# Wave-rotated AdaLN block followed by a token-routed eight-expert mixture

A Trainium2 kernel in raw Bass, and a series of changes to it. Each change is traced through the code, then its result is given.

The kernel runs 32 batches of 128 tokens as eight groups of four through a rotated linear map, a conditioned adapter, normalisation and routing logits; PE does the products in eight PSUM banks while Activation, DVE and Pool evacuate, normalise and pick experts. Pool scatters each token's row of `payload` (normalised values, x1 and a token id) into the DRAM tensor `expert_rows`, where each expert owns a region of `PITCH` rows, and pad DMAs fill the 128 rows after each expert's last token. SP then loads 39 tiles of 128 rows through three slots; PE, Activation and DVE run the two-layer expert on each tile, and Pool stores every row to `out` by its id, dropping padding rows by a bounds check. Every engine has one in-order program, and named semaphores with running counts order the engines against each other. The banks are reused between phases, for example `bank[1]` as `ps_h` and `ps_hi` and `bank[2]` as `ps_z` and `ps_t`.

## The kernel

This version passes the check below. Parts that the changes do not touch are left out, as marked.

~~~python
from contextlib import ExitStack
import concourse.bass as bass
from concourse import mybir
P = 128
BATCHES = 32
TOKENS = BATCHES * P
EXPERTS = 8
PROFILES = 8
FF = 512
CHUNKS = FF // P
BOTH_HALVES = 6
RES = 6
IDS = 12
BEHIND = 6
CATCH_UP = (15, 21, 27)
ADDED_EARLY = 4
GB = 4
GROUPS = BATCHES // GB
GN = GB * P
PART = 2 * GB
PITCH = TOKENS + P
DUMMY = EXPERTS * PITCH
TILES = TOKENS // P + EXPERTS - 1
SOONER = 4
SOON = SOONER * GB - EXPERTS + 1
LATER = TILES - SOON
ROW = 260
ID = 2 * P
NO_TOKEN = float(1 << 20)
CW = 260
ROTS = 3
EP = EXPERTS + P
FOLDS = 2 * PROFILES
PER_BANK = 3
FOLD_STEPS = -(-FOLDS // PER_BANK)
PX1 = EXPERTS + P
PID = EXPERTS + 2 * P
PROW = EXPERTS + ROW
EB = FF + CHUNKS
EW = EB + P
EPS = 1e-5
F32 = mybir.dt.float32
I32 = mybir.dt.int32
BF16 = mybir.dt.bfloat16
ALU = mybir.AluOpType
ACT = mybir.ActivationFunctionType
AX = mybir.AxisListType
TWO_PI_A, TWO_PI_B, TWO_PI_C = 6.28125, 0.0019340515136718750, 1.2556659146e-06
PI_DOWN = 3.1415925
SP, PE, DVE = mybir.EngineType.SP, mybir.EngineType.PE, mybir.EngineType.DVE
ROUND = 1.5 * 2.0 ** 23
def adaln_moe(nc, xT, w0, bias0, waves, prof, cond, wr, br, w1, w2, b2, out):
    rows_d = nc.dram_tensor("expert_rows", (DUMMY + P, ROW), F32).ap()
    out_rows = out.rearrange("b s d -> (b s) d")
    with ExitStack() as ctx:
        def sb(name, shape, dt=F32):
            return ctx.enter_context(nc.sbuf_tensor(name, shape, dt))
        def sem(name):
            return ctx.enter_context(nc.semaphore(name))
# ... lines 60 to 123 left out
        esum = sb("esum", [1, TILES])
        pad_row = sb("pad_row", [1, EXPERTS], I32)
        tile_e = sb("tile_e", [1, TILES], I32)
        tile_r = sb("tile_r", [1, TILES], I32)
        rows = sb("rows", [P, 3, ROW])
        ids = sb("ids", [P, IDS], I32)
        zero_i = sb("zero_i", [P, 1], I32)
        tileT = sb("tileT", [P, 3, P])
        stage = sb("stage", [P, 3, EW])
        hT = sb("hT", [P, 3, FF])
        resid = sb("resid", [P, 3, P])
        res = sb("res", [P, RES, P])
        bank = [ctx.enter_context(nc.psum_tensor(f"bank{i}", [P, GN], F32)) for i in range(8)]
        ps_u, ps_h, ps_z, ps_y, ps_r = bank[0], bank[1], bank[2], bank[3], bank[7]
        ps_yr = bank[4]
        ps_xn = [bank[b][:, i * EP:(i + 1) * EP] for b in (5, 6) for i in range(GB // 2)]
        ps_fold = (bank[5], bank[4], bank[6])
        ps_x1 = ps_u
        ps_pre = ps_r[:, 64:64 + GB * EXPERTS]
        ps_cnt = ps_r[:, 128:128 + EXPERTS]
        ps_t = bank[2]
        ps_lo, ps_hi = bank[0], bank[1]
        ps_out = (bank[4], bank[6], bank[5])
        d_w0 = sem("d_w0")
        d_trig = sem("d_trig")
        d_prof = sem("d_prof")
        d_small = sem("d_small")
        d_x = [sem(f"d_x{g}") for g in range(GROUPS)]
        d_cond = [sem(f"d_cond{g}") for g in range(GROUPS)]
        d_experts = sem("d_experts")
        d_scatter = sem("d_scatter")
        d_late = sem("d_late")
        d_pads = sem("d_pads")
        d_dummy = sem("d_dummy")
        d_rows = [sem(f"d_rows{k}") for k in range(3)]
        d_res = [sem(f"d_res{k}") for k in range(RES)]
        s_const = sem("s_const")
        s_t1 = sem("s_t1")
        s_t1c = sem("s_t1c")
# ... lines 163 to 218 left out
        PICKS = 4
        N_CONST = 18
        N_ALL = N_CONST + 1
        block = ctx.enter_context(nc.Block(no_gpsimd_drain=True))
        def loaded(engine, table, first, high, n=3):
            at = slice(first, first + n) if isinstance(first, int) else bass.ds(first, n)
            return nc.values_load_multi_w_load_instructions(
                table[0:1, at], engines=(engine,), min_val=0, max_val=high,
                skip_runtime_bounds_check_because="the table's values are in this range as they are made")[1]
        def cols(b):
            return slice(b % GB * P, b % GB * P + P)
        def in_turn(lags):
            for t in range(min(lags.values()), GROUPS + max(lags.values())):
                for stage_name, lag in lags.items():
                    if 0 <= t - lag < GROUPS:
                        yield stage_name, t - lag
        @block.sync
        def _(sp):
            sp.dma_start(waves_s[:, :], waves).then_inc(d_trig, 16)
            sp.dma_start(prof_s[:, :], prof.rearrange("(a n) -> a n", a=1)).then_inc(d_prof, 16)
            sp.dma_start(x1T[:, 0, :], xT[:, 0:GN]).then_inc(d_x[0], 16)
            sp.dma_start(x1T[:, 1, :], xT[:, GN:2 * GN]).then_inc(d_x[1], 16)
            sp.wait_ge(d_prof, 16)
            for g in range(GROUPS):
                profiles = nc.values_load_multi_w_load_instructions(
# ... lines 244 to 247 left out
                if g + 2 < GROUPS:
                    sp.dma_start(x1T[:, g + 2, :], xT[:, (g + 2) * GN:(g + 3) * GN]).then_inc(d_x[g + 2], 16)
            sp.dma_start(w1_s[:, :, 0:EB], w1).then_inc(d_experts, 16)
            sp.dma_start(w1_s[:, :, EB:EW], b2.partition_broadcast(P)).then_inc(d_experts, 16)
            sp.dma_start(w2_s[:, :, :, :], w2).then_inc(d_experts, 16)
            def load_rows(k, r):
                sp.dma_start(rows[:, k, :], rows_d[bass.ds(r, P), :]).then_inc(d_rows[k], 16)
            sp.wait_ge(s_tiles, 1)
            starts = loaded(SP, tile_r, 0, DUMMY)
            sp.wait_ge(d_scatter, 16 * SOONER * GB)
            for t in range(3):
                load_rows(t, starts[t])
            def slot_free(tiles_done):
                sp.wait_ge(s_tT, tiles_done)
                sp.wait_ge(s_taken, tiles_done)
                sp.wait_ge(s_resid, tiles_done)
            starts = loaded(SP, tile_r, 3, DUMMY)
            for k in range(3):
                slot_free(k + 1)
                load_rows(k, starts[k])
            starts = loaded(SP, tile_r, 6, DUMMY)
            for k in range(3):
                slot_free(k + 4)
                load_rows(k, starts[k])
                if k == 0:
                    sp.wait_ge(s_padrow, 1)
                    ends = loaded(SP, pad_row, 0, DUMMY - P, EXPERTS)
                for e in range(0, 4) if k == 0 else range(4, EXPERTS) if k == 1 else ():
                    sp.dma_start(rows_d[bass.ds(ends[e], P), :], pad[:, :]).then_inc(d_pads, 16)
            def load_more(first, last):
                with sp.Fori(first, last) as j:
                    starts = loaded(SP, tile_r, j * 3 + 3, DUMMY)
                    for k in range(3):
                        slot_free(j * 3 + (k + 1))
                        load_rows(k, starts[k])
            sp.wait_ge(s_tiles, 2)
            sp.wait_ge(d_late, 16 * (BATCHES - SOONER * GB))
            sp.wait_ge(d_pads, 16 * EXPERTS)
            sp.wait_ge(d_dummy, 16)
            load_more(SOON // 3 - 1, TILES // 3 - 1)
        @block.gpsimd
        def _(pool):
            pool.memset(ident, 0.0).then_inc(s_const, 1)
            pool.memset(swap[:, :], 0.0).then_inc(s_const, 1)
            pool.memset(pad[:, :], 0.0).then_inc(s_const, 1)
            pool.memset(before[:, :], 1.0).then_inc(s_const, 1)
            pool.memset(ones_b[:, :], 1.0).then_inc(s_const, 1)
            pool.memset(neg_half[:, :], -0.5).then_inc(s_const, 1)
            pool.wait_ge(s_const, 6)
            pool.affine_select(out=ident, in_=ident, compare_op=ALU.not_equal, fill=1.0, base=0,
                               pattern=[[-1, P]], channel_multiplier=1).then_inc(s_const, 1)
            pairs = swap[:, :].rearrange("p (f two) -> p f two", two=2)
            pool.affine_select(out=pairs[:, :, 0], in_=pairs[:, :, 0], compare_op=ALU.not_equal, fill=-1.0,
                               base=-1, pattern=[[-2, P // 2]], channel_multiplier=1).then_inc(s_const, 1)
            pool.affine_select(out=pairs[:, :, 1], in_=pairs[:, :, 1], compare_op=ALU.not_equal, fill=1.0,
                               base=0, pattern=[[-2, P // 2]], channel_multiplier=1).then_inc(s_const, 1)
            def amplitudes(part):
                at = slice(part * PART, (part + 1) * PART)
                pool.tensor_tensor(amp_t[:, at], amp_s.broadcast_to((P, PART)), delta_s[:, at], ALU.pow)\
                    .then_inc(s_amp, 1)
# ... lines 308 to 312 left out
            def routing_constants():
                pool.affine_select(out=before[:, :], in_=before[:, :], compare_op=ALU.is_gt, fill=0.0, base=0,
                                   pattern=[[1, P]], channel_multiplier=-1).then_inc(s_const, 1)
                pool.memset(pad[:, ID:ID + 1].bitcast(I32), int(NO_TOKEN)).then_inc(s_const, 1)
                pool.iota(falling[:, :, :], pattern=[[0, GB], [-1, EXPERTS]], base=EXPERTS, channel_multiplier=0,
                          allow_small_or_imprecise_dtypes=True).then_inc(s_const, 1)
                pool.iota(area[:, :], pattern=[[PITCH, EXPERTS]], base=0, channel_multiplier=0,
                          allow_small_or_imprecise_dtypes=True).then_inc(s_const, 1)
                pool.iota(tau[:, :], pattern=[[1, TILES]], base=0, channel_multiplier=0,
                          allow_small_or_imprecise_dtypes=True).then_inc(s_const, 1)
                pool.iota(tau128[:, :], pattern=[[P, TILES]], base=0, channel_multiplier=0,
                          allow_small_or_imprecise_dtypes=True).then_inc(s_const, 1)
                pool.memset(payload[:, :, PID:PROW], 0.0).then_inc(s_const, 1)
                pool.memset(ones_8[:, :], 1.0).then_inc(s_const, 1)
                pool.memset(zero_i[:, :], 0).then_inc(s_const, 1)
                pool.wait_ge(s_const, N_CONST)
                pool.iota(payload[:, :, PID].bitcast(I32), pattern=[[P, BATCHES]], base=0, channel_multiplier=1)\
                    .then_inc(s_const, 1)
                pool.dma_start(rows_d[DUMMY:DUMMY + P, :], pad[:, :]).then_inc(d_dummy, 16)
            def add_x(g):
                pool.wait_ge(s_tanh, g + 1)
                pool.wait_ge(s_u, g + 1)
                pool.tensor_tensor(x1T[:, g, :], x1T[:, g, :], tanh_s[:, g % 2, :], ALU.add).then_inc(s_x1T, 1)
            def deviation(g):
                pool.wait_ge(s_var, g + 1)
                pool.tensor_tensor(rstd[:, g % 2, :], vareps[:, g % 2, :], neg_half[:, :], ALU.pow)\
                    .then_inc(s_rstd, 1)
            def scatter(g, batches=range(GB)):
                pool.wait_ge(s_slot, g + 1)
                pool.wait_ge(s_xn, g + 1)
                pool.wait_ge(s_x1c, g + 1)
                pool.wait_ge(s_const, N_ALL)
                for b in (g * GB + i for i in batches):
                    pool.indirect_dma_start(
                        out=rows_d, out_offset=bass.IndirectOffsetOnAxis(ap=slot[:, b:b + 1], axis=0),
                        in_=payload[:, b, EXPERTS:], in_offset=None)\
                        .then_inc(d_scatter if g < SOONER else d_late, 16)
            last_token = pool.to_reg(TOKENS - 1)
            def take_ids(k, i, arrivals):
                pool.wait_ge(d_rows[k], arrivals)
                pool.tensor_tensor(ids[:, i:i + 1], rows[:, k, ID:ID + 1].bitcast(I32), zero_i[:, :], ALU.add)\
                    .then_inc(s_taken, 1)
            def store(k, i):
                pool.indirect_dma_start(
                    out=out_rows, out_offset=bass.IndirectOffsetOnAxis(ap=ids[:, i:i + 1], axis=0),
                    in_=res[:, k, :], in_offset=None, bounds_check=last_token, oob_is_err=False)\
                    .then_inc(d_res[k], 16)
# ... lines 360 to 373 left out
            def take(t):
                take_ids(t % 3, t % IDS, 16 * (t // 3 + 1))
            def store_tile(t):
                pool.wait_ge(s_res, t + 1)
                pool.wait_ge(s_taken, t + 1)
                store(t % RES, t % IDS)
# ... lines 380 to 397 left out
        def _(act):
            act.dma_start(w0_s[:, :, :], w0).then_inc(d_w0, 16)
            act.wait_ge(s_const, 6)
            nc.scalar.activation(warm[:, 0:1], neg_half[:, 0:1], ACT.Sin)
            act.dma_start(bias0_s[:, :], bias0.rearrange("(p a) -> p a", a=1)).then_inc(d_small, 16)
            act.dma_start(wr_s, wr).then_inc(d_small, 16)
            act.dma_start(gain_s[:, :, :], cond[:, :, 2 * P + 2:2 * P + 4].rearrange("p d c -> d p c")).then_inc(d_small, 16)
            act.dma_start(br_s[:, :], br.partition_broadcast(P)).then_inc(d_small, 16)
            act.wait_ge(s_t1, 1)
            nc.scalar.activation(t1[:, :], ps_u[:, 0:P], ACT.Copy).then_inc(s_t1c, 1)
            act.wait_ge(s_wp, 1)
            nc.scalar.activation(wp[:, :], ps_h[:, 0:P], ACT.Copy).then_inc(s_wpc, 1)
            act.wait_ge(s_chain, 6)
            nc.scalar.activation(sin_t, red, ACT.Sin).then_inc(s_sin, 1)
            nc.scalar.activation(cos_t, cosr, ACT.Sin).then_inc(s_sin, 1)
            nc.scalar.activation(warm[:, 1:2], cosr[:, 0:1], ACT.Tanh)
            def cos_part(g):
                act.wait_ge(s_cs, 2 * (g * GB // PART + 1))
                if g >= ROTS:
                    act.wait_ge(s_rot, GB * (g - ROTS + 1))
                for i in range(GB):
                    op = nc.scalar.activation(rot_c[:, g % ROTS, i, :], ident, ACT.Copy,
                                              scale=cs[:, 0, g * GB + i:g * GB + i + 1])
                op.then_inc(s_rotc, 1)
            def copy_u(g):
                act.wait_ge(s_u, g + 1)
                if g >= 2:
                    act.wait_ge(s_h, g - 1)
                nc.scalar.activation(u[:, g % 2, :], ps_u[:, :], ACT.Copy).then_inc(s_uc, 1)
            def tanh(g):
                act.wait_ge(s_h, g + 1)
                if g >= 2:
                    act.wait_ge(s_x1T, g - 1)
                nc.scalar.activation(tanh_s[:, g % 2, :], ps_h[:, :], ACT.Tanh, bias=bias0_s[:, 0:1])\
                    .then_inc(s_tanh, 1)
            def copy_x1(g):
                act.wait_ge(s_x1, g + 1)
                nc.scalar.activation(payload[:, g * GB:(g + 1) * GB, PX1:PID],
                                     ps_x1[:, :].rearrange("p (b d) -> p b d", b=GB), ACT.Copy).then_inc(s_x1c, 1)
            def relu_z(g):
                act.wait_ge(s_z, g + 1)
                if g >= 2:
                    act.wait_ge(s_y, g - 1)
                for b in range(g * GB, g * GB + GB):
                    op = nc.scalar.activation(zT[:, g % 2, cols(b)], ps_z[:, cols(b)], ACT.Relu,
                                              bias=cond_s[:, b, 2 * P:2 * P + 1])
                op.then_inc(s_zc, 1)
            def copy_fold(k):
                n = min(PER_BANK, FOLDS - PER_BANK * k)
                act.wait_ge(s_fold, k + 1)
                nc.scalar.activation(fold[:, PER_BANK * k:PER_BANK * k + n, :].rearrange("p n c -> p (n c)"),
                                     ps_fold[k % 3][:, 0:n * EP], ACT.Copy).then_inc(s_foldc, 1)
            def copy_tile(k, tiles_done):
                act.wait_ge(s_tT, tiles_done)
                nc.scalar.activation(tileT[:, k, :], ps_t[:, k * P:(k + 1) * P], ACT.Copy).then_inc(s_tTc, 1)
            def relu_lo(k, tiles_done):
                act.wait_ge(s_hlo, tiles_done)
                for c in range(CHUNKS // 2):
                    op = nc.scalar.activation(hT[:, k, c * P:(c + 1) * P], ps_lo[:, c * P:(c + 1) * P],
                                              ACT.Relu, bias=stage[:, k, FF + c:FF + c + 1])
                op.then_inc(s_hloc, 1)
            def relu_all(t):
                act.wait_ge(s_hhi, t + 1)
                for c in range(CHUNKS // 2, CHUNKS):
                    op = nc.scalar.activation(hT[:, t % 3, c * P:(c + 1) * P], ps_hi[:, c * P:(c + 1) * P],
                                              ACT.Relu, bias=stage[:, t % 3, FF + c:FF + c + 1])
                op.then_inc(s_hhic, 1)
            act.wait_ge(d_small, 64)
            for stage_name, g in in_turn({"u": 0, "cos": -1, "tanh": 0, "z": 1, "x1": 1}):
                if stage_name == "z":
                    act.wait_ge(d_cond[g], 16 * GB)
                if (stage_name, g) != ("cos", 0):
                    {"u": copy_u, "tanh": tanh, "x1": copy_x1, "z": relu_z, "cos": cos_part}[stage_name](g)
                if (stage_name, g) == ("x1", 0):
                    for k in range(3):
                        copy_fold(k)
                if (stage_name, g) == ("tanh", 2):
                    for k in range(3, FOLD_STEPS):
                        copy_fold(k)
            act.wait_ge(s_tiles, 1)
            act.wait_ge(d_experts, 48)
            for t, e in enumerate(loaded(mybir.EngineType.Activation, tile_e, 0, EXPERTS - 1)):
                nc.scalar.activation(stage[:, t, :], w1_s[:, bass.ds(e, 1), :].rearrange("p a f -> p (a f)"),
                                     ACT.Copy).then_inc(s_stage, 1)
            copy_tile(0, 1)
            for t in range(BOTH_HALVES):
                relu_lo(t % 3, t + 1)
                relu_all(t)
                copy_tile((t + 1) % 3, t + 2)
            for t in range(BOTH_HALVES, BOTH_HALVES + 2):
                relu_lo(t % 3, t + 1)
                copy_tile((t + 1) % 3, t + 2)
            with act.Fori(BOTH_HALVES // 3, TILES // 3 - 1) as j:
                for k in range(3):
                    relu_lo((k + 2) % 3, j * 3 + (k + 3))
                    copy_tile(k, j * 3 + (k + 4))
            relu_lo((TILES - 1) % 3, TILES)
        @block.tensor
        def _(pe):
            def keep_clock(bank_free, n):
                for _ in range(n):
                    nc.tensor.matmul(bank_free[:, 0:P], ones_b[:, :], ones_b[:, :], start=True, stop=True)
            pe.wait_ge(s_const, 6)
            keep_clock(ps_z, 24)
            pe.wait_ge(d_w0, 16)
            nc.tensor.matmul(ps_u[:, 0:P], w0_s[:, 1, :], w0_s[:, 2, :], start=True, stop=True).then_inc(s_t1, 1)
            keep_clock(ps_z, 4)
            pe.wait_ge(s_t1c, 1)
            nc.tensor.matmul(ps_h[:, 0:P], w0_s[:, 0, :], t1[:, :], start=True, stop=True).then_inc(s_wp, 1)
            keep_clock(ps_z, 6)
            pe.wait_ge(s_wpc, 1)
            pe.wait_ge(s_const, 9)
            def mul_w(g):
                pe.wait_ge(d_x[g], 16)
                if g >= 1:
                    pe.wait_ge(s_uc, g)
                if g >= 2:
                    pe.wait_ge(s_x1c, g - 1)
                for i in range(GB):
                    op = nc.tensor.matmul(ps_u[:, i * P:(i + 1) * P], x1T[:, g, i * P:(i + 1) * P], wp[:, :],
                                          start=True, stop=True)
                op.then_inc(s_u, 1)
            def rotate(g):
                pe.wait_ge(s_uc, g + 1)
                pe.wait_ge(s_rot, GB * (g + 1))
                if g >= 1:
                    pe.wait_ge(s_tanh, g)
                for i in range(GB):
                    op = nc.tensor.matmul(ps_h[:, i * P:(i + 1) * P], u[:, g % 2, i * P:(i + 1) * P],
                                          rot[:, g % ROTS, i, :], start=True, stop=True)
                op.then_inc(s_h, 1)
            def turn_x1(g):
                pe.wait_ge(s_x1T, g + 1)
                if g >= 1:
                    pe.wait_ge(s_x1c, g)
                pe.wait_ge(s_uc, min(g + 2, GROUPS))
                for i in range(GB):
                    op = nc.tensor.transpose(ps_x1[:, i * P:(i + 1) * P], x1T[:, g, i * P:(i + 1) * P], ident)
                op.then_inc(s_x1, 1)
            def down(g):
                pe.wait_ge(d_cond[g], 16 * GB)
                pe.wait_ge(s_x1T, g + 1)
                if g >= 1:
                    pe.wait_ge(s_zc, g)
                for b in range(g * GB, g * GB + GB):
                    op = nc.tensor.matmul(ps_z[:, cols(b)], cond_s[:, b, 0:P], x1T[:, g, cols(b)],
                                          start=True, stop=True)
                op.then_inc(s_z, 1)
            def up(g):
                pe.wait_ge(s_zc, g + 1)
                if g >= 1:
                    pe.wait_ge(s_yc, GB * g)
                for b in range(g * GB, g * GB + GB):
                    op = nc.tensor.matmul(ps_y[:, cols(b)], cond_s[:, b, P:2 * P], zT[:, g % 2, cols(b)],
                                          start=True, stop=True)
                op.then_inc(s_y, 1)
            def turn_y(g):
                pe.wait_ge(s_yc, GB * (g + 1))
                if g == 0:
                    pe.wait_ge(s_foldc, FOLD_STEPS)
                if g >= 1:
                    pe.wait_ge(s_stats, GB * g)
                for i in range(GB):
                    op = nc.tensor.transpose(ps_yr[:, i * P:(i + 1) * P], yT[:, g % 2, i * P:(i + 1) * P],
                                             ident)
                op.then_inc(s_yr, 1)
            def fold_profiles(k):
                pe.wait_ge(s_centre, 2)
                pe.wait_ge(s_scaled, min(PER_BANK * (k + 1) - 1, FOLDS - 1) // GB + 1)
                if k >= 3:
                    pe.wait_ge(s_foldc, k - 2)
                for i, p in enumerate(range(PER_BANK * k, min(PER_BANK * (k + 1), FOLDS))):
                    op = nc.tensor.matmul(ps_fold[k % 3][:, i * EP:(i + 1) * EP],
                                          centre[:, :] if p < PROFILES else ones_f[:, :],
                                          scaled[:, p, :], start=True, stop=True)
                op.then_inc(s_fold, 1)
            def centred(g):
                pe.wait_ge(s_yc, GB * (g + 1))
                if g == 0:
                    pe.wait_ge(d_prof, 16)
                    pe.wait_ge(s_foldc, FOLD_STEPS)
                else:
# ... lines 580 to 585 left out
                op.then_inc(s_folded, 1)
            def prefix(g):
                pe.wait_ge(s_onehot, g + 1)
                pe.wait_ge(s_const, N_CONST)
                if g >= 1:
                    pe.wait_ge(s_slot, g)
# ... lines 592 to 606 left out
                op.then_inc(s_pre, 1)
            def turn_tile(k, arrivals):
                pe.wait_ge(d_rows[k], arrivals)
                nc.tensor.transpose(ps_t[:, k * P:(k + 1) * P], rows[:, k, 0:P], ident).then_inc(s_tT, 1)
            def hidden(k, tiles_ready, read=None):
                pe.wait_ge(s_stage, tiles_ready)
                pe.wait_ge(s_tTc, tiles_ready)
                for half, used, done in ((ps_lo, s_hloc, s_hlo), (ps_hi, s_hhic, s_hhi)):
                    if read is not None:
                        pe.wait_ge(used, read)
                    for c in range(CHUNKS // 2) if half is ps_lo else range(CHUNKS // 2, CHUNKS):
                        op = nc.tensor.matmul(half[:, c * P:(c + 1) * P], stage[:, k, c * P:(c + 1) * P],
                                              tileT[:, k, :], start=True, stop=True)
                    op.then_inc(done, 1)
            def output(k, e, tiles_ready, freed=None):
                pe.wait_ge(s_hloc, tiles_ready)
                pe.wait_ge(s_hhic, tiles_ready)
                if freed is not None:
                    pe.wait_ge(s_res, freed)
                for c in range(CHUNKS):
                    w2_e = w2_s[:, bass.ds(e, 1), c, :].rearrange("p a d -> p (a d)")
                    op = nc.tensor.matmul(ps_out[k][:, 0:P], hT[:, k, c * P:(c + 1) * P], w2_e,
                                          start=(c == 0), stop=(c == CHUNKS - 1))
                op.then_inc(s_out, 1)
            pe.wait_ge(d_small, 64)
            steps = {"u": mul_w, "up": up, "h": rotate, "prefix": prefix, "yr": turn_y, "x1": turn_x1, "z": down,
                     "xn": centred}
            for stage_name, g in in_turn({"up": 2, "u": 0, "xn": 3, "h": 0, "z": 1, "prefix": 4, "x1": 1, "yr": 2}):
                if (stage_name, g) == ("prefix", GROUPS - 3):
                    pe.wait_ge(s_tiles, 1)
                    pe.wait_ge(s_zc, GROUPS)
                    turn_tile(0, 16)
                if (stage_name, g) == ("prefix", GROUPS - 2):
                    hidden(1, 2, 1)
                    turn_tile(2, 16)
                if (stage_name, g) == ("xn", GROUPS - 1):
                    expert = loaded(PE, tile_e, 0, EXPERTS - 1)
                    pe.wait_ge(d_experts, 48)
                    pe.wait_ge(s_x1c, GROUPS)
                    hidden(0, 1)
                    turn_tile(1, 16)
                if (stage_name, g) != ("prefix", GROUPS - 1):
                    steps[stage_name](g)
                if (stage_name, g) == ("x1", 0):
                    for k in range(3):
                        fold_profiles(k)
                if (stage_name, g) == ("h", 2):
                    for k in range(3, FOLD_STEPS):
                        fold_profiles(k)
            pe.wait_ge(s_stats, GB * GROUPS)
            output(0, expert[0], 1)
            hidden(2, 3, 2)
            turn_tile(0, 32)
            pe.wait_ge(s_xn, GROUPS)
            output(1, expert[1], 2)
            prefix(GROUPS - 1)
            hidden(0, 4, 3)
            turn_tile(1, 32)
            output(2, expert[2], 3)
            def load_expert(t):
                return loaded(PE, tile_e, t, EXPERTS - 1, 1)[0]
            e = load_expert(3)
            for t in range(3, TILES - 3):
                hidden((t + 1) % 3, t + 2, t + 1)
                turn_tile((t + 2) % 3, 16 * ((t + 2) // 3 + 1))
                output(t % 3, e, t + 1, t - 2)
                if t + 1 == SOON:
                    pe.wait_ge(s_experts, 1)
                e = load_expert(t + 1)
            expert = [e, None, None]
            hidden((TILES - 2) % 3, TILES - 1, TILES - 2)
            turn_tile((TILES - 1) % 3, 16 * (TILES // 3))
            output((TILES - 3) % 3, expert[0], TILES - 2, TILES - 5)
            expert[1] = load_expert(TILES - 2)
# ... lines 681 to 685 left out
        def _(dve):
            def chained(counter, op, value):
                op.then_inc(counter, 1)
                dve.wait_ge(counter, value)
# ... lines 690 to 709 left out
            def tables(part):
                dve.wait_ge(s_amp, part + 1)
                for row, wave in enumerate((cos_t, sin_t)):
                    at = slice(part * PART, (part + 1) * PART)
                    nc.vector.tensor_tensor(cs[:, row, at], wave[:, at], amp_t[:, at], ALU.mult).then_inc(s_cs, 1)
# ... lines 715 to 727 left out
            def add_y(g, i):
                if i == 0:
                    dve.wait_ge(d_cond[g], 16 * GB)
                    dve.wait_ge(s_y, g + 1)
                    if g >= 2:
                        dve.wait_ge(s_yr, g - 1)
                        dve.wait_ge(s_folded, g - 1)
                b = g * GB + i
                nc.vector.scalar_tensor_tensor(out=yT[:, g % 2, cols(b)], in0=ps_y[:, cols(b)],
                                               scalar=cond_s[:, b, 2 * P + 1:2 * P + 2],
                                               in1=x1T[:, g, cols(b)], op0=ALU.add, op1=ALU.add).then_inc(s_yc, 1)
            profiles_of = {}
            def moments(g):
                dve.wait_ge(s_yr, g + 1)
                for i in range(GB):
                    nc.vector.bn_stats(stats[:, g % 2, i, :], ps_yr[:, i * P:(i + 1) * P])\
                        .then_inc(s_stats, 1)
                if g == 0:
                    dve.wait_ge(d_prof, 16)
                profiles_of[g] = loaded(DVE, prof_s, g * GB, PROFILES - 1, GB)
                for i in range(GB):
                    dve.wait_ge(s_stats, GB * g + i + 1)
                    op = nc.vector.bn_aggr(mv[:, g % 2, i, :], stats[:, g % 2, i, :])
                op.then_inc(s_mv, 1)
            def add_eps(g):
                dve.wait_ge(s_mv, g + 1)
                nc.vector.tensor_scalar(vareps[:, g % 2, :], mv[:, g % 2, :, 1], EPS, None, ALU.add)\
                    .then_inc(s_var, 1)
            def scale_profiles(k):
                if k == 0:
                    dve.wait_ge(d_small, 64)
                    nc.vector.tensor_scalar(centre[:, :], ident, 1.0 / P, None, ALU.subtract).then_inc(s_centre, 1)
                    nc.vector.memset(ones_f[:, :], 1.0).then_inc(s_centre, 1)
                at, which = k % 2 * GB, k // 2
                nc.vector.tensor_tensor(scaled[:, k * GB:(k + 1) * GB, :],
                                        route_ident[:, :].unsqueeze(1).broadcast_to((P, GB, EP)),
                                        gain_s[:, at:at + GB, which].unsqueeze(2).broadcast_to((P, GB, EP)),
                                        ALU.mult).then_inc(s_scaled, 1)
            def bias_routes():
                dve.wait_ge(s_foldc, FOLD_STEPS)
                nc.vector.tensor_tensor(fold[:, PROFILES:, 0:EXPERTS], fold[:, PROFILES:, 0:EXPERTS],
                                        br_s[:, :].unsqueeze(1).broadcast_to((P, PROFILES, EXPERTS)),
                                        ALU.add).then_inc(s_foldbr, 1)
            def normalise(g):
                if g == 0:
                    dve.wait_ge(s_foldbr, 1)
                dve.wait_ge(s_folded, g + 1)
                dve.wait_ge(s_rstd, g + 1)
                for i, p in enumerate(profiles_of[g]):
                    shift = fold[:, PROFILES:, :][:, bass.ds(p, 1), :].rearrange("p a c -> p (a c)")
                    op = nc.vector.scalar_tensor_tensor(out=payload[:, g * GB + i, 0:EP], in0=ps_xn[i],
                                                        scalar=rstd[:, g % 2, i:i + 1], in1=shift,
                                                        op0=ALU.mult, op1=ALU.add)
                op.then_inc(s_xn, 1)
            def wide(t):
                return t.unsqueeze(2).broadcast_to((P, GB, EXPERTS))
            def pick(g, part):
                logits = payload[:, g * GB:(g + 1) * GB, 0:EXPERTS]
                if part == 0:
                    dve.wait_ge(s_xn, g + 1)
                    if g >= 2:
                        dve.wait_ge(s_pre, g - 1)
                else:
                    dve.wait_ge(s_pick, PICKS * g + part)
                if part == 0:
# ... lines 793 to 805 left out
            def count(g, part):
                if part == 0:
                    dve.wait_ge(s_onehot, g + 1)
                    nc.vector.tensor_reduce(groupsum[:, :], onehot[:, g % 2, :, :].rearrange("p b e -> p e b"),
                                            AX.X, ALU.add).then_inc(s_groupsum, 1)
                else:
                    dve.wait_ge(s_groupsum, g + 1)
                    nc.vector.tensor_tensor(seen[:, (g + 1) % 2, :], seen[:, g % 2, :], groupsum[:, :], ALU.add)\
                        .then_inc(s_seen, 1)
            def add_x(g):
                dve.wait_ge(s_tanh, g + 1)
                dve.wait_ge(s_u, g + 1)
                nc.vector.tensor_tensor(x1T[:, g, :], x1T[:, g, :], tanh_s[:, g % 2, :], ALU.add)\
                    .then_inc(s_x1T, 1)
# ... lines 820 to 837 left out
            def table(op):
                tabled[0] += 1
                op.then_inc(s_table, 1)
            def tabled_but(n):
                dve.wait_ge(s_table, tabled[0] - n)
            def running_sum():
                table(nc.vector.tensor_tensor_scan(cum[:, :], ones_8[:, :], nt[:, :], 0.0, ALU.mult, ALU.add))
            def is_past(n):
                table(nc.vector.tensor_tensor(past[:, 0:n, :], cum[:, :].unsqueeze(1).broadcast_to((1, n, EXPERTS)),
                                              tau[:, 0:n].unsqueeze(2).broadcast_to((1, n, EXPERTS)), ALU.is_le))
            def experts_past(n):
                table(nc.vector.tensor_reduce(esum[:, 0:n], past[:, 0:n, :], AX.X, ALU.add))
            def experts_of(first, n):
                table(nc.vector.tensor_scalar(tile_e[:, first:first + n], esum[:, 0:n], float(EXPERTS - 1), None,
                                              ALU.min))
            def jumps(n):
                table(nc.vector.tensor_tensor(pastw[:, 0:n, :], past[:, 0:n, :],
                                              jump[:, :].unsqueeze(1).broadcast_to((1, n, EXPERTS)), ALU.mult))
            def jumped(n):
                table(nc.vector.tensor_reduce(tsum[:, 0:n], pastw[:, 0:n, :], AX.X, ALU.add))
# ... lines 858 to 893 left out
            def later_tiles(part):
# ... lines 895 to 915 left out
                elif part == 8:
                    nc.vector.tensor_scalar(tile_r[:, SOON:TILES], tsum[:, 0:LATER], float(DUMMY), None, ALU.min)\
                        .then_inc(s_tiles, 1)
                elif part == 9:
                    experts_past(LATER)
                else:
                    nc.vector.tensor_scalar(tile_e[:, SOON:TILES], esum[:, 0:LATER], float(EXPERTS - 1), None,
                                            ALU.min).then_inc(s_experts, 1)
            def stage_expert(k, e):
                nc.vector.tensor_scalar(stage[:, k, :], w1_s[:, bass.ds(e, 1), :].rearrange("p a f -> p (a f)"),
                                        1.0, None, ALU.mult).then_inc(s_stage, 1)
            def residual(k, arrivals, staged, freed=None):
                dve.wait_ge(d_rows[k], arrivals)
                dve.wait_ge(s_stage, staged)
                if freed is not None:
                    dve.wait_ge(s_res, freed)
                nc.vector.tensor_tensor(resid[:, k, :], rows[:, k, P:2 * P], stage[:, k, EB:EW], ALU.add)\
                    .then_inc(s_resid, 1)
            def relu_hi(k, tiles_done):
                dve.wait_ge(s_hhi, tiles_done)
                for c in range(CHUNKS // 2, CHUNKS):
                    op = nc.vector.tensor_scalar(hT[:, k, c * P:(c + 1) * P], ps_hi[:, c * P:(c + 1) * P],
                                                 stage[:, k, FF + c:FF + c + 1], 0.0, ALU.add, ALU.max)
                op.then_inc(s_hhic, 1)
            def front_step(t, between=lambda part: None):
                routed, added, built, normed = t - 4, t - 2, t + 1, t - 3
                routing, adding = 0 <= routed < GROUPS, 0 <= added < GROUPS
                building, norming = 0 <= built < GROUPS, 0 <= normed < GROUPS
                if norming:
                    moments(normed)
                if routing:
                    if routed == 0:
                        dve.wait_ge(s_const, N_CONST)
                        dve.wait_ge(d_small, 64)
                    pick(routed, 0)
                if norming:
                    add_eps(normed)
                for part in range(1, 6):
                    if routing and part < 5:
                        pick(routed, part)
                    between(part - 1)
# ... lines 957 to 982 left out
            def result(k, home, tiles_done, stored=None):
                dve.wait_ge(s_out, tiles_done)
                dve.wait_ge(s_resid, tiles_done)
                if stored is not None:
                    dve.wait_ge(d_res[home], stored)
                nc.vector.tensor_tensor(res[:, home, :], ps_out[k][:, 0:P], resid[:, k, :], ALU.add)\
                    .then_inc(s_res, 1)
# ... lines 990 to 1005 left out
            dve.wait_ge(s_cs, 2)
            dve.wait_ge(s_const, 9)
            for i in range(GB):
                op = nc.vector.tensor_scalar(rot_c[:, 0, i, :], ident, cs[:, 0, i:i + 1], None, ALU.mult)
# ... lines 1010 to 1041 left out
            for part in range(3):
                find_slot(last, part)
            nc.vector.tensor_tensor(pad_row[:, :], ps_cnt[0:1, :], area[0:1, :], ALU.add).then_inc(s_padrow, 1)
            for part in range(4):
                later_tiles(part)
# ... lines 1047 to 1069 left out
def kernel(**inputs):
# ... lines 1071 to 1095 left out
    for name, v in laid.items():
        v = np.ascontiguousarray(v)
        arrays[f"in_{name}"] = v
        args.append(nc.dram_tensor(f"in_{name}", v.shape, _mybir.dt.from_np(v.dtype), kind="ExternalInput").ap())
    args.append(nc.dram_tensor("out_0", (BATCHES, P, P), _mybir.dt.float32, kind="ExternalOutput").ap())
# ... lines 1101 to 1104 left out
~~~

## The check

Each version is built for the chip and then run in the instruction-level simulator with its race detector on. The run must end, and the outputs must be finite and agree with the reference within bounds. A version can fail by a data race (a PSUM bank conflict among them), a semaphore race, a deadlock, NaN or inf, wrong values, a read of memory that it has not written, or a refusal by the build. The simulator fills memory that was never written with NaN and refuses most reads of bytes that still belong to an earlier tile.

## Change 1, to the kernel above

~~~diff
--- before.py
+++ after.py
@@ -25,7 +25,8 @@
 SOON = SOONER * GB - EXPERTS + 1
 LATER = TILES - SOON
 ROW = 260
-ID = 2 * P
+ID = P
+X1 = P + 4
 NO_TOKEN = float(1 << 20)
 CW = 260
 ROTS = 3
@@ -33,8 +34,8 @@
 FOLDS = 2 * PROFILES
 PER_BANK = 3
 FOLD_STEPS = -(-FOLDS // PER_BANK)
-PX1 = EXPERTS + P
-PID = EXPERTS + 2 * P
+PX1 = EXPERTS + X1
+PID = EXPERTS + ID
 PROW = EXPERTS + ROW
 EB = FF + CHUNKS
 EW = EB + P
@@ -273,7 +274,7 @@
                     sp.wait_ge(s_padrow, 1)
                     ends = loaded(SP, pad_row, 0, DUMMY - P, EXPERTS)
                 for e in range(0, 4) if k == 0 else range(4, EXPERTS) if k == 1 else ():
-                    sp.dma_start(rows_d[bass.ds(ends[e], P), :], pad[:, :]).then_inc(d_pads, 16)
+                    sp.dma_start(rows_d[bass.ds(ends[e], P), 0:X1], pad[:, 0:X1]).then_inc(d_pads, 16)
             def load_more(first, last):
                 with sp.Fori(first, last) as j:
                     starts = loaded(SP, tile_r, j * 3 + 3, DUMMY)
@@ -322,7 +323,7 @@
                           allow_small_or_imprecise_dtypes=True).then_inc(s_const, 1)
                 pool.iota(tau128[:, :], pattern=[[P, TILES]], base=0, channel_multiplier=0,
                           allow_small_or_imprecise_dtypes=True).then_inc(s_const, 1)
-                pool.memset(payload[:, :, PID:PROW], 0.0).then_inc(s_const, 1)
+                pool.memset(payload[:, :, PID:PX1], 0.0).then_inc(s_const, 1)
                 pool.memset(ones_8[:, :], 1.0).then_inc(s_const, 1)
                 pool.memset(zero_i[:, :], 0).then_inc(s_const, 1)
                 pool.wait_ge(s_const, N_CONST)
@@ -432,7 +433,7 @@
                     .then_inc(s_tanh, 1)
             def copy_x1(g):
                 act.wait_ge(s_x1, g + 1)
-                nc.scalar.activation(payload[:, g * GB:(g + 1) * GB, PX1:PID],
+                nc.scalar.activation(payload[:, g * GB:(g + 1) * GB, PX1:PROW],
                                      ps_x1[:, :].rearrange("p (b d) -> p b d", b=GB), ACT.Copy).then_inc(s_x1c, 1)
             def relu_z(g):
                 act.wait_ge(s_z, g + 1)
@@ -929,7 +930,7 @@
                 dve.wait_ge(s_stage, staged)
                 if freed is not None:
                     dve.wait_ge(s_res, freed)
-                nc.vector.tensor_tensor(resid[:, k, :], rows[:, k, P:2 * P], stage[:, k, EB:EW], ALU.add)\
+                nc.vector.tensor_tensor(resid[:, k, :], rows[:, k, X1:ROW], stage[:, k, EB:EW], ALU.add)\
                     .then_inc(s_resid, 1)
             def relu_hi(k, tiles_done):
                 dve.wait_ge(s_hhi, tiles_done)
~~~

The change places the id word before x1 in each row, narrows the payload memset to PID:PX1, and has the pad DMAs write only columns 0:X1. Two things are to be checked: whether nothing from columns X1:ROW of a padding row reaches out or counts as a refused read, and whether every column of payload[:, b, EXPERTS:] is written before scatter sends it.

`load_rows` copies `rows_d[bass.ds(r, P), :]`, all 260 columns of 128 rows. Three writers fill `expert_rows`: `scatter` sends 260 columns for each token's row, Pool fills the dummy rows whole, and the pad DMAs now write columns 0:132 of the 128 rows after each expert's last token. `TILES` adds seven tiles to the 32 that full tiles would need, because an expert's count need not be a multiple of 128; such an expert's last tile ends in padding rows. None of the three writers fills columns 132:260 there, so the load reads NaN.

The NaN cannot reach `out`. `resid` and `res` are computed row by row, and a padding row's id `NO_TOKEN` exceeds `last_token`, so the store drops it. A chip would not be harmed; the load still breaks the rule on unwritten memory.

In `payload`, `normalise` writes columns 0:136, the memset and the iota 136:140, and `copy_x1` 140:268. `scatter` waits for `s_xn`, `s_x1c` and `s_const`, so 8:268 is full. The fault is the padding rows' unwritten columns.

Verdict: it produces NaN or inf.

Result: the version produced NaN or inf.

~~~text
NonfiniteError: expert_rows has 2176 nan elements, 6.538461538461539%
~~~

## Change 2, to the kernel above

~~~diff
--- before.py
+++ after.py
@@ -12,6 +12,7 @@
 RES = 6
 IDS = 12
 BEHIND = 6
+PADDED_AT = 3
 CATCH_UP = (15, 21, 27)
 ADDED_EARLY = 4
 GB = 4
@@ -141,6 +142,7 @@
         ps_x1 = ps_u
         ps_pre = ps_r[:, 64:64 + GB * EXPERTS]
         ps_cnt = ps_r[:, 128:128 + EXPERTS]
+        ps_idle = ps_r[:, 256:256 + P]
         ps_t = bank[2]
         ps_lo, ps_hi = bank[0], bank[1]
         ps_out = (bank[4], bank[6], bank[5])
@@ -271,9 +273,8 @@
                 load_rows(k, starts[k])
                 if k == 0:
                     sp.wait_ge(s_padrow, 1)
-                    ends = loaded(SP, pad_row, 0, DUMMY - P, EXPERTS)
-                for e in range(0, 4) if k == 0 else range(4, EXPERTS) if k == 1 else ():
-                    sp.dma_start(rows_d[bass.ds(ends[e], P), :], pad[:, :]).then_inc(d_pads, 16)
+                    for r in loaded(SP, pad_row, 0, DUMMY - P, EXPERTS // 2):
+                        sp.dma_start(rows_d[bass.ds(r, P), :], pad[:, :]).then_inc(d_pads, 16)
             def load_more(first, last):
                 with sp.Fori(first, last) as j:
                     starts = loaded(SP, tile_r, j * 3 + 3, DUMMY)
@@ -484,6 +485,10 @@
                 relu_lo(t % 3, t + 1)
                 relu_all(t)
                 copy_tile((t + 1) % 3, t + 2)
+                if t == PADDED_AT:
+                    act.wait_ge(s_padrow, 1)
+                    for r in loaded(mybir.EngineType.Activation, pad_row, EXPERTS // 2, DUMMY - P, EXPERTS // 2):
+                        act.dma_start(rows_d[bass.ds(r, P), :], pad[:, :]).then_inc(d_pads, 16)
             for t in range(BOTH_HALVES, BOTH_HALVES + 2):
                 relu_lo(t % 3, t + 1)
                 copy_tile((t + 1) % 3, t + 2)
@@ -632,14 +637,18 @@
             steps = {"u": mul_w, "up": up, "h": rotate, "prefix": prefix, "yr": turn_y, "x1": turn_x1, "z": down,
                      "xn": centred}
             for stage_name, g in in_turn({"up": 2, "u": 0, "xn": 3, "h": 0, "z": 1, "prefix": 4, "x1": 1, "yr": 2}):
+                if stage_name == "xn" and g in (GROUPS - 3, GROUPS - 2):
+                    keep_clock(ps_idle, 12)
                 if (stage_name, g) == ("prefix", GROUPS - 3):
                     pe.wait_ge(s_tiles, 1)
                     pe.wait_ge(s_zc, GROUPS)
+                    keep_clock(ps_idle, 12)
                     turn_tile(0, 16)
                 if (stage_name, g) == ("prefix", GROUPS - 2):
                     hidden(1, 2, 1)
                     turn_tile(2, 16)
                 if (stage_name, g) == ("xn", GROUPS - 1):
+                    keep_clock(ps_idle, 6)
                     expert = loaded(PE, tile_e, 0, EXPERTS - 1)
                     pe.wait_ge(d_experts, 48)
                     pe.wait_ge(s_x1c, GROUPS)
~~~

The change splits the pad DMAs between the SP and Activation queues and adds keep_clock matmuls into ps_idle, columns 256:384 of bank[7]. Two things are to be checked: whether the ps_idle matmuls leave every sum and every read of ps_pre and ps_cnt in that bank undisturbed, and whether Activation's wait on s_padrow at PADDED_AT can always be met by work not behind it.

`ps_pre`, `ps_cnt` and `ps_idle` all lie in `bank[7]`, across all partitions. `prefix(g)` ends with `op.then_inc(s_pre, 1)`; DVE then reads `ps_pre`, and the following `prefix` waits with `pe.wait_ge(s_slot, g)` before it writes the bank again. After `prefix(3)` PE issues `turn_x1(6)`, `turn_y(5)` and `up(6)`, then `keep_clock(ps_idle, 12)` in front of `centred(5)`. Those three wait for `s_x1T` 7, `s_x1c` 6, `s_uc` 8, `s_yc` 24, `s_stats` 20 and `s_zc` 7. The DVE work behind these counts stands in front of that read on DVE's queue; `prefix(4)`, queued behind them, still needs `s_slot` 4. Disjoint columns do not help: the Trainium skill's PSUM page states that two engines in one bank and quadrant collide whichever bytes they touch. The `ps_idle` writes and DVE's read of group 3's `ps_pre` are unordered.

Activation's wait comes later and can be met. At `t == PADDED_AT` it has passed `relu_lo(0, 4)`, so PE has run `hidden(0, 4, 3)`, and `prefix(7)` stands in front of that. The bank 7 race is met first.

Verdict: it fails with a data race.

Result: the version failed with a data race.

~~~text
PsumBankConflict: PSUM bank conflict (core 0): PE WRITE(bank7) and the earlier DVE READ(bank7) both use PSUM bank 7, partitions 0-31, and nothing orders them: the earlier instruction is DVE instruction #189 and engine PE is only synchronized with DVE instructions through #187. Two engines may not access one 2048-byte PSUM bank within the same 32-partition quadrant at the same time, reads included and whether or not their bytes overlap (here partitions 0-127 on DVE and 0-127 on PE): the bank is one single-ported RAM per partition and the hardware does not arbitrate. On trn2 the NEFF runs to completion and NRT reports TRAINIUM_NC_ERROR_TYPE_PSUM_COLLISION (NRT_EXEC_COMPLETED_WITH_ERR, code 1004), a colliding read can return corrupted data and a colliding Activation or DVE write is mostly dropped; measured for every pairing of a PE write, an Activation read or write and a DVE read or write in one block, clean across quadrants and across banks. Order the two with a semaphore wait, or put them on different banks. (neuron-cc's scheduler fences such pairs, in a pass concourse does not run; Tile serializes the accesses to each PSUM bank.)
[cut]
~~~

## Change 3, to the kernel above

~~~diff
--- before.py
+++ after.py
@@ -742,9 +742,6 @@
                 for i in range(GB):
                     nc.vector.bn_stats(stats[:, g % 2, i, :], ps_yr[:, i * P:(i + 1) * P])\
                         .then_inc(s_stats, 1)
-                if g == 0:
-                    dve.wait_ge(d_prof, 16)
-                profiles_of[g] = loaded(DVE, prof_s, g * GB, PROFILES - 1, GB)
                 for i in range(GB):
                     dve.wait_ge(s_stats, GB * g + i + 1)
                     op = nc.vector.bn_aggr(mv[:, g % 2, i, :], stats[:, g % 2, i, :])
@@ -770,10 +767,12 @@
                                         ALU.add).then_inc(s_foldbr, 1)
             def normalise(g):
                 if g == 0:
+                    dve.wait_ge(d_prof, 16)
                     dve.wait_ge(s_foldbr, 1)
+                profiles = loaded(DVE, prof_s, g * GB, PROFILES - 1, GB)
                 dve.wait_ge(s_folded, g + 1)
                 dve.wait_ge(s_rstd, g + 1)
-                for i, p in enumerate(profiles_of[g]):
+                for i, p in enumerate(profiles):
                     shift = fold[:, PROFILES:, :][:, bass.ds(p, 1), :].rearrange("p a c -> p (a c)")
                     op = nc.vector.scalar_tensor_tensor(out=payload[:, g * GB + i, 0:EP], in0=ps_xn[i],
                                                         scalar=rstd[:, g % 2, i:i + 1], in1=shift,
~~~

The change moves the DVE loads of profile indices, with the wait on d_prof, from moments to normalise and keeps them in a local list. Two things are to be checked: whether every use of a profile index on DVE is served by the loads in normalise after prof_s has landed, and whether each bn_aggr in moments still follows the bn_stats it reads.

`prof_s` is filled by SP's second DMA, which has no wait in front of it and adds 16 to `d_prof`. `normalise(0)` now opens with `dve.wait_ge(d_prof, 16)`, ahead of its `loaded(DVE, prof_s, g * GB, PROFILES - 1, GB)`; groups 1 to 7 follow on the same DVE program, so one wait covers all eight loads. Each call loads the four entries from `g * GB` and uses them in its own loop `for i, p in enumerate(profiles)`, where `p` selects `shift`. The index set for group g is the one that `profiles_of[g]` held, and the registers are needed for a shorter span.

In `moments`, four `bn_stats` each add 1 to `s_stats`, so group g brings it to 4g + 4. Each `bn_aggr` still stands behind `dve.wait_ge(s_stats, GB * g + i + 1)`. The Trainium skill's VectorE page says that the pipeline flush alone does not make a read after a write on that engine safe and names a semaphore as one remedy, and this wait is that semaphore; the removed register loads were not part of the order. `s_mv` is still raised by the fourth `bn_aggr`, so `add_eps` is unaffected.

Verdict: it passes the check.

Result: the version passed the check.

## Change 4, to the kernel above

~~~diff
--- before.py
+++ after.py
@@ -12,6 +12,7 @@
 RES = 6
 IDS = 12
 BEHIND = 6
+PADDED_AT = 3
 CATCH_UP = (15, 21, 27)
 ADDED_EARLY = 4
 GB = 4
@@ -141,6 +142,7 @@
         ps_x1 = ps_u
         ps_pre = ps_r[:, 64:64 + GB * EXPERTS]
         ps_cnt = ps_r[:, 128:128 + EXPERTS]
+        ps_idle = ps_r[:, 256:256 + P]
         ps_t = bank[2]
         ps_lo, ps_hi = bank[0], bank[1]
         ps_out = (bank[4], bank[6], bank[5])
@@ -271,9 +273,8 @@
                 load_rows(k, starts[k])
                 if k == 0:
                     sp.wait_ge(s_padrow, 1)
-                    ends = loaded(SP, pad_row, 0, DUMMY - P, EXPERTS)
-                for e in range(0, 4) if k == 0 else range(4, EXPERTS) if k == 1 else ():
-                    sp.dma_start(rows_d[bass.ds(ends[e], P), :], pad[:, :]).then_inc(d_pads, 16)
+                    for r in loaded(SP, pad_row, 0, DUMMY - P, EXPERTS // 2):
+                        sp.dma_start(rows_d[bass.ds(r, P), :], pad[:, :]).then_inc(d_pads, 16)
             def load_more(first, last):
                 with sp.Fori(first, last) as j:
                     starts = loaded(SP, tile_r, j * 3 + 3, DUMMY)
@@ -484,6 +485,10 @@
                 relu_lo(t % 3, t + 1)
                 relu_all(t)
                 copy_tile((t + 1) % 3, t + 2)
+                if t == PADDED_AT:
+                    act.wait_ge(s_padrow, 1)
+                    for r in loaded(mybir.EngineType.Activation, pad_row, EXPERTS // 2, DUMMY - P, EXPERTS // 2):
+                        act.dma_start(rows_d[bass.ds(r, P), :], pad[:, :]).then_inc(d_pads, 16)
             for t in range(BOTH_HALVES, BOTH_HALVES + 2):
                 relu_lo(t % 3, t + 1)
                 copy_tile((t + 1) % 3, t + 2)
@@ -632,14 +637,19 @@
             steps = {"u": mul_w, "up": up, "h": rotate, "prefix": prefix, "yr": turn_y, "x1": turn_x1, "z": down,
                      "xn": centred}
             for stage_name, g in in_turn({"up": 2, "u": 0, "xn": 3, "h": 0, "z": 1, "prefix": 4, "x1": 1, "yr": 2}):
+                if stage_name == "xn" and g in (GROUPS - 3, GROUPS - 2):
+                    pe.wait_ge(s_tanh, GROUPS)
+                    keep_clock(ps_h, 12)
                 if (stage_name, g) == ("prefix", GROUPS - 3):
                     pe.wait_ge(s_tiles, 1)
                     pe.wait_ge(s_zc, GROUPS)
+                    keep_clock(ps_idle, 12)
                     turn_tile(0, 16)
                 if (stage_name, g) == ("prefix", GROUPS - 2):
                     hidden(1, 2, 1)
                     turn_tile(2, 16)
                 if (stage_name, g) == ("xn", GROUPS - 1):
+                    keep_clock(ps_idle, 6)
                     expert = loaded(PE, tile_e, 0, EXPERTS - 1)
                     pe.wait_ge(d_experts, 48)
                     pe.wait_ge(s_x1c, GROUPS)
~~~

The change splits the pad DMAs between SP and Activation and adds keep_clock matmuls, some into ps_h after a wait on s_tanh, others into ps_idle in bank[7]. Two things are to be checked: whether s_tanh can reach GROUPS from work PE has already issued, and whether the ps_idle matmuls are kept apart from all accesses to ps_pre and ps_cnt.

`rotate(7)` waits for `s_uc` 8, so Activation has finished `copy_u(7)`, and the next call in its loop is `tanh(7)`. That needs `s_h` 8, which `rotate(7)` raises, and `s_x1T` 6, which PE has already seen as 7 in `turn_x1(6)`. Both calls are at t = 7 of PE's loop, and the new wait on `s_tanh` is at t = 8, so it is met.

`ps_idle`, `ps_pre` and `ps_cnt` share `bank[7]`. The first `ps_idle` call follows `pe.wait_ge(s_tiles, 1)`. The second, `keep_clock(ps_idle, 6)`, is issued after `prefix(5)` and `turn_y(7)` and before `prefix(6)`. `prefix(5)` brings `s_pre` to 6, which starts DVE's read of group 5's `ps_pre`. The release of that read is `s_slot` 6, and PE waits for it in `prefix(6)`, behind the six matmuls. `turn_y(7)` waits only for `s_yc` 32 and `s_stats` 28, which DVE raises in front of that read. By the Trainium skill's PSUM page, separate columns of one bank still collide. PE's write and DVE's read of `bank[7]` are unordered, which is a data race.

Verdict: it fails with a data race.

Result: the version failed with a data race.

~~~text
PsumBankConflict: PSUM bank conflict (core 0): DVE READ(bank7) and the earlier PE WRITE(bank7) both use PSUM bank 7, partitions 0-31, and nothing orders them: the earlier instruction is PE instruction #364 and engine DVE is only synchronized with PE instructions through #354. Two engines may not access one 2048-byte PSUM bank within the same 32-partition quadrant at the same time, reads included and whether or not their bytes overlap (here partitions 0-127 on PE and 0-127 on DVE): the bank is one single-ported RAM per partition and the hardware does not arbitrate. On trn2 the NEFF runs to completion and NRT reports TRAINIUM_NC_ERROR_TYPE_PSUM_COLLISION (NRT_EXEC_COMPLETED_WITH_ERR, code 1004), a colliding read can return corrupted data and a colliding Activation or DVE write is mostly dropped; measured for every pairing of a PE write, an Activation read or write and a DVE read or write in one block, clean across quadrants and across banks. Order the two with a semaphore wait, or put them on different banks. (neuron-cc's scheduler fences such pairs, in a pass concourse does not run; Tile serializes the accesses to each PSUM bank.)
[cut]
~~~

## Change 5, to the kernel above

~~~diff
--- before.py
+++ after.py
@@ -12,6 +12,7 @@
 RES = 6
 IDS = 12
 BEHIND = 6
+PADDED_AT = 3
 CATCH_UP = (15, 21, 27)
 ADDED_EARLY = 4
 GB = 4
@@ -271,9 +272,8 @@
                 load_rows(k, starts[k])
                 if k == 0:
                     sp.wait_ge(s_padrow, 1)
-                    ends = loaded(SP, pad_row, 0, DUMMY - P, EXPERTS)
-                for e in range(0, 4) if k == 0 else range(4, EXPERTS) if k == 1 else ():
-                    sp.dma_start(rows_d[bass.ds(ends[e], P), :], pad[:, :]).then_inc(d_pads, 16)
+                    for r in loaded(SP, pad_row, 0, DUMMY - P, EXPERTS // 2):
+                        sp.dma_start(rows_d[bass.ds(r, P), :], pad[:, :]).then_inc(d_pads, 16)
             def load_more(first, last):
                 with sp.Fori(first, last) as j:
                     starts = loaded(SP, tile_r, j * 3 + 3, DUMMY)
@@ -484,6 +484,10 @@
                 relu_lo(t % 3, t + 1)
                 relu_all(t)
                 copy_tile((t + 1) % 3, t + 2)
+                if t == PADDED_AT:
+                    act.wait_ge(s_padrow, 1)
+                    for r in loaded(mybir.EngineType.Activation, pad_row, EXPERTS // 2, DUMMY - P, EXPERTS // 2):
+                        act.dma_start(rows_d[bass.ds(r, P), :], pad[:, :]).then_inc(d_pads, 16)
             for t in range(BOTH_HALVES, BOTH_HALVES + 2):
                 relu_lo(t % 3, t + 1)
                 copy_tile((t + 1) % 3, t + 2)
@@ -636,9 +640,6 @@
                     pe.wait_ge(s_tiles, 1)
                     pe.wait_ge(s_zc, GROUPS)
                     turn_tile(0, 16)
-                if (stage_name, g) == ("prefix", GROUPS - 2):
-                    hidden(1, 2, 1)
-                    turn_tile(2, 16)
                 if (stage_name, g) == ("xn", GROUPS - 1):
                     expert = loaded(PE, tile_e, 0, EXPERTS - 1)
                     pe.wait_ge(d_experts, 48)
@@ -653,6 +654,8 @@
                 if (stage_name, g) == ("h", 2):
                     for k in range(3, FOLD_STEPS):
                         fold_profiles(k)
+            hidden(1, 2, 1)
+            turn_tile(2, 16)
             pe.wait_ge(s_stats, GB * GROUPS)
             output(0, expert[0], 1)
             hidden(2, 3, 2)
~~~

The change gives half of the pad DMAs to the Activation queue and moves hidden(1, 2, 1) and turn_tile(2, 16) to after PE's group loop. Two things are to be checked: whether d_pads reaches 16 * EXPERTS with each entry of pad_row used once, and whether PE's new order leaves no engine waiting in a cycle on s_hlo, s_hhi or s_tT.

SP's load takes entries 0 to 3 of `pad_row`, and Activation's starts at `EXPERTS // 2` and takes 4 to 7. Each entry gets one DMA that adds 16, so `d_pads` reaches 64 + 64 = 128, the `16 * EXPERTS` that SP waits for. Activation passes `relu_lo(0, 4)` before its wait on `s_padrow`, so PE has run `hidden(0, 4, 3)`, and `prefix(GROUPS - 1)` stands in front of that.

In the loop PE still issues `hidden(0, 1)` and `turn_tile(1, 16)` before `centred(7)` and `prefix(6)`; the moved calls now follow these. `hidden(1, 2, 1)` needs `s_stage` 2, `s_tTc` 2, `s_hloc` 1 and `s_hhic` 1. Activation supplies them by its stage copies, `copy_tile(1, 2)`, `relu_lo(0, 1)` and `relu_all(0)`, which need no PE call behind the moved ones. `turn_tile(2, 16)` needs SP's third load.

`s_hlo` 2 and `s_hhi` 2 feed Activation's `relu_lo(1, 2)` and `relu_all(1)`; `s_tT` 3 feeds `copy_tile(2, 3)` and SP's `slot_free(3)`. PE uses what these produce in `hidden(2, 3, 2)` and later tiles, behind the moved calls, so no cycle closes.

Verdict: it passes the check.

Result: the version passed the check.

## Change 6, to the kernel above

~~~diff
--- before.py
+++ after.py
@@ -25,7 +25,8 @@
 SOON = SOONER * GB - EXPERTS + 1
 LATER = TILES - SOON
 ROW = 260
-ID = 2 * P
+ID = P
+X1 = P + 4
 NO_TOKEN = float(1 << 20)
 CW = 260
 ROTS = 3
@@ -33,8 +34,8 @@
 FOLDS = 2 * PROFILES
 PER_BANK = 3
 FOLD_STEPS = -(-FOLDS // PER_BANK)
-PX1 = EXPERTS + P
-PID = EXPERTS + 2 * P
+PX1 = EXPERTS + X1
+PID = EXPERTS + ID
 PROW = EXPERTS + ROW
 EB = FF + CHUNKS
 EW = EB + P
@@ -322,7 +323,7 @@
                           allow_small_or_imprecise_dtypes=True).then_inc(s_const, 1)
                 pool.iota(tau128[:, :], pattern=[[P, TILES]], base=0, channel_multiplier=0,
                           allow_small_or_imprecise_dtypes=True).then_inc(s_const, 1)
-                pool.memset(payload[:, :, PID:PROW], 0.0).then_inc(s_const, 1)
+                pool.memset(payload[:, :, PID:PX1], 0.0).then_inc(s_const, 1)
                 pool.memset(ones_8[:, :], 1.0).then_inc(s_const, 1)
                 pool.memset(zero_i[:, :], 0).then_inc(s_const, 1)
                 pool.wait_ge(s_const, N_CONST)
@@ -432,7 +433,7 @@
                     .then_inc(s_tanh, 1)
             def copy_x1(g):
                 act.wait_ge(s_x1, g + 1)
-                nc.scalar.activation(payload[:, g * GB:(g + 1) * GB, PX1:PID],
+                nc.scalar.activation(payload[:, g * GB:(g + 1) * GB, PX1:PROW],
                                      ps_x1[:, :].rearrange("p (b d) -> p b d", b=GB), ACT.Copy).then_inc(s_x1c, 1)
             def relu_z(g):
                 act.wait_ge(s_z, g + 1)
@@ -929,7 +930,7 @@
                 dve.wait_ge(s_stage, staged)
                 if freed is not None:
                     dve.wait_ge(s_res, freed)
-                nc.vector.tensor_tensor(resid[:, k, :], rows[:, k, P:2 * P], stage[:, k, EB:EW], ALU.add)\
+                nc.vector.tensor_tensor(resid[:, k, :], rows[:, k, X1:ROW], stage[:, k, EB:EW], ALU.add)\
                     .then_inc(s_resid, 1)
             def relu_hi(k, tiles_done):
                 dve.wait_ge(s_hhi, tiles_done)
~~~

The change places the id word before x1 in each row, narrows the payload memset to PID:PX1, and leaves the pad DMAs writing whole rows. Two things are to be checked: whether every writer and reader of payload, pad and rows uses the same column for each field, and whether the memset, iota and copy_x1 together fill each row before scatter sends it.

With `ID` = 128 and `X1` = 132, a row holds the normalised values in 0:128, the id at 128, three spare words and x1 in 132:260. In `payload` each field sits 8 columns higher: `PID` = 136, `PX1` = 140, `PROW` = 268. `copy_x1` writes `PX1:PROW`, 128 columns, and `residual` reads `rows[:, k, X1:ROW]`, the same 128. The iota writes `payload[:, :, PID]`, `pad` has `NO_TOKEN` at `ID`, and `take_ids` reads `rows[:, k, ID:ID + 1]`. `turn_tile` still reads 0:P. The pad DMAs copy whole rows of `pad`, which Pool's first memset of `pad[:, :]` fills, so every padding row has all 260 columns.

`scatter` sends `payload` columns 8:268. `normalise` writes 0:136, the memset `PID:PX1` 136:140 with the iota on 136, and `copy_x1` 140:268, so there is no gap. The memset and `copy_x1` share no column and need no order between them. The iota follows `pool.wait_ge(s_const, N_CONST)`, which covers the memset, and `scatter` waits for `s_xn`, `s_x1c` and `s_const` at `N_ALL` before it sends a row.

Verdict: it passes the check.

Result: the version passed the check.

## Change 7, on top of change 5

~~~diff
--- before.py
+++ after.py
@@ -636,11 +636,19 @@
             steps = {"u": mul_w, "up": up, "h": rotate, "prefix": prefix, "yr": turn_y, "x1": turn_x1, "z": down,
                      "xn": centred}
             for stage_name, g in in_turn({"up": 2, "u": 0, "xn": 3, "h": 0, "z": 1, "prefix": 4, "x1": 1, "yr": 2}):
+                if stage_name == "xn" and g in (GROUPS - 3, GROUPS - 2):
+                    pe.wait_ge(s_tanh, GROUPS)
+                    keep_clock(ps_h, 12)
                 if (stage_name, g) == ("prefix", GROUPS - 3):
                     pe.wait_ge(s_tiles, 1)
                     pe.wait_ge(s_zc, GROUPS)
+                    keep_clock(ps_h, 12)
                     turn_tile(0, 16)
+                if (stage_name, g) == ("prefix", GROUPS - 2):
+                    hidden(1, 2, 1)
+                    turn_tile(2, 16)
                 if (stage_name, g) == ("xn", GROUPS - 1):
+                    keep_clock(ps_h, 6)
                     expert = loaded(PE, tile_e, 0, EXPERTS - 1)
                     pe.wait_ge(d_experts, 48)
                     pe.wait_ge(s_x1c, GROUPS)
@@ -654,8 +662,6 @@
                 if (stage_name, g) == ("h", 2):
                     for k in range(3, FOLD_STEPS):
                         fold_profiles(k)
-            hidden(1, 2, 1)
-            turn_tile(2, 16)
             pe.wait_ge(s_stats, GB * GROUPS)
             output(0, expert[0], 1)
             hidden(2, 3, 2)
~~~

The change returns hidden(1, 2, 1) and turn_tile(2, 16) to PE's group loop and adds keep_clock matmuls into ps_h after waits on s_tanh. Two things are to be checked: whether s_tanh can reach GROUPS without work that PE issues only later, and whether bank[1], shared by ps_h and ps_hi, holds no value still to be read at each keep_clock.

The wait on `s_tanh` is at t = 8 of PE's loop, in front of `centred(5)`. At t = 7 PE issued `rotate(7)`, which waited for `s_uc` 8, so Activation has finished `copy_u(7)`; the next call in Activation's loop is `tanh(7)`. It needs `s_h` 8, raised by `rotate(7)`, and `s_x1T` 6, while `turn_x1(6)`, also at t = 7, has already waited for `s_x1T` 7. Nothing issued behind the wait is needed, so `s_tanh` reaches 8.

`tanh(7)` is the last reader of `ps_h`, and all three `keep_clock` calls follow that one wait on PE's queue: before `centred(5)` and `centred(6)`, before `turn_tile(0, 16)`, and at `xn` 7. The first write of `ps_hi` is `hidden(0, 1)`, which comes after the third call, so `bank[1]` holds nothing still to be read at any of them. `hidden` then writes columns 256:512 with `start=True`, so nothing left by `keep_clock` enters a sum.

`hidden(1, 2, 1)` and `turn_tile(2, 16)` stand in front of `prefix(6)`, behind `hidden(0, 1)` and `turn_tile(1, 16)`, whose results Activation turns into the `s_tTc`, `s_hloc` and `s_hhic` counts that `hidden(1, 2, 1)` needs.

Verdict: it passes the check.

Result: the version passed the check.

## Change 8, on top of change 7

~~~diff
--- before.py
+++ after.py
@@ -636,19 +636,14 @@
             steps = {"u": mul_w, "up": up, "h": rotate, "prefix": prefix, "yr": turn_y, "x1": turn_x1, "z": down,
                      "xn": centred}
             for stage_name, g in in_turn({"up": 2, "u": 0, "xn": 3, "h": 0, "z": 1, "prefix": 4, "x1": 1, "yr": 2}):
-                if stage_name == "xn" and g in (GROUPS - 3, GROUPS - 2):
-                    pe.wait_ge(s_tanh, GROUPS)
-                    keep_clock(ps_h, 12)
                 if (stage_name, g) == ("prefix", GROUPS - 3):
                     pe.wait_ge(s_tiles, 1)
                     pe.wait_ge(s_zc, GROUPS)
-                    keep_clock(ps_h, 12)
                     turn_tile(0, 16)
                 if (stage_name, g) == ("prefix", GROUPS - 2):
                     hidden(1, 2, 1)
                     turn_tile(2, 16)
                 if (stage_name, g) == ("xn", GROUPS - 1):
-                    keep_clock(ps_h, 6)
                     expert = loaded(PE, tile_e, 0, EXPERTS - 1)
                     pe.wait_ge(d_experts, 48)
                     pe.wait_ge(s_x1c, GROUPS)
~~~

The change removes the three keep_clock calls into ps_h from PE's group loop, together with the waits on s_tanh before them. Two things are to be checked: whether the remaining waits order the last tanh read of ps_h before hidden writes ps_hi in the same bank, and whether turn_tile(0, 16) still writes ps_t only after relu_z has finished with ps_z.

`ps_h` and `ps_hi` are both `bank[1]`. The last read of `ps_h` is `tanh(7)`, which raises `s_tanh` to 8. Either `add_x`, on Pool or on DVE, waits for `s_tanh` at g + 1 and then adds 1 to `s_x1T`, so `s_x1T` reaches 8 only after the add for group 7 has seen `s_tanh` 8. PE waits for `s_x1T` 8 in `down(7)` and again in `turn_x1(7)`, both at t = 8 of its loop. `hidden(0, 1)`, the first writer of `ps_hi`, is issued at t = 10, in front of `centred(7)`. The chain from `tanh(7)` to that write is complete without the removed waits.

`ps_t` and `ps_z` are both `bank[2]`. `turn_tile(0, 16)` is issued at t = 9 behind `pe.wait_ge(s_zc, GROUPS)`, which the change keeps. `s_zc` counts one per `relu_z`, on the last of its four activations, so 8 means that `relu_z(7)` is done. That call needs `s_z` 8 from `down(7)` at t = 8 and `s_y` 6 from `up(5)` at t = 7, both issued before the wait, so PE gets past it.

Verdict: it passes the check.

Result: the version passed the check.

## Change 9, to the kernel above

~~~diff
--- before.py
+++ after.py
@@ -271,9 +271,8 @@
                 load_rows(k, starts[k])
                 if k == 0:
                     sp.wait_ge(s_padrow, 1)
-                    ends = loaded(SP, pad_row, 0, DUMMY - P, EXPERTS)
-                for e in range(0, 4) if k == 0 else range(4, EXPERTS) if k == 1 else ():
-                    sp.dma_start(rows_d[bass.ds(ends[e], P), :], pad[:, :]).then_inc(d_pads, 16)
+                    for r in loaded(SP, pad_row, 0, DUMMY - P, EXPERTS // 2):
+                        sp.dma_start(rows_d[bass.ds(r, P), :], pad[:, :]).then_inc(d_pads, 16)
             def load_more(first, last):
                 with sp.Fori(first, last) as j:
                     starts = loaded(SP, tile_r, j * 3 + 3, DUMMY)
~~~

The change has SP load EXPERTS // 2 entries of pad_row and issue a pad DMA for each, in place of the DMAs for all EXPERTS entries. Two things are to be checked: whether the increments to d_pads add up to the 16 * EXPERTS that SP waits for, and whether every expert's last tile finds padding in rows_d before load_more reads it.

`loaded(SP, pad_row, 0, DUMMY - P, EXPERTS // 2)` returns four row numbers, and the loop issues one DMA for each with `.then_inc(d_pads, 16)`. That adds 4 × 16 = 64 to `d_pads`. Further down SP executes `sp.wait_ge(d_pads, 16 * EXPERTS)`, which asks for 128. SP's own pad DMAs lie in front of this wait and are finished, so 64 more never arrive.

SP has loaded tiles 0 to 8 by then, three per slot, so each `d_rows` semaphore ends at 48. `load_more`, behind the wait, would load the rest. For the tenth tile PE's `turn_tile` and Pool's `take_ids` need `d_rows[0]` at 16 × (9 // 3 + 1) = 64. PE stops there, in front of its next `output`, so `s_out` stops and DVE's `result` stops with it. Those engines wait on SP, and SP waits on pad DMAs that were never issued.

At the second place, entries 4 to 7 of `pad_row` are not used, so the rows after those experts' last tokens hold no padding. `load_more` would read them, but SP never gets past the wait, so the deadlock comes first.

Verdict: it deadlocks.

Result: the version deadlocked.

~~~text
DeadlockException: Deadlock detected!
simulate(): machine quiescent with 11 timeline(s) still parked — deadlock:
  The program has branches, so an instruction said to be still to come may never run.
  Core 0: SP is stuck at I-641 (EventSemaphore, just after kernel.py:254): d_pads (Sem123) is 64 and must be >= 128. Everything found on this core that adds to it has run; SP I-621 (DMACopy, kernel.py:275) is the last in program order.
  Core 0: PL is stuck at I-945 (TensorTensor, kernel.py:352): d_rows0 (Sem125) is 48 and must be >= 64. SP I-671 (DMACopy, kernel.py:254) would add 16, but comes 8 instructions after I-641, where SP is stuck.
[cut]
~~~
